# A change to a kernel

A Trainium2 kernel in raw Bass. Each change is traced through the code before it is run; then its result is given, and at the end why.

## The inputs

The reference program's inputs, by name, type and shape:

~~~text
L0_attn_x: float32 [2, 4096, 512]
L0_attn_Wq: float32 [512, 512]
L0_attn_Wk: float32 [512, 512]
L0_attn_Wv: float32 [512, 512]
L0_attn_Wa: float32 [512, 16]
L0_attn_ba: float32 [16]
L0_attn_Wb: float32 [512, 16]
L0_attn_bb: float32 [16]
L0_attn_Wg: float32 [512, 512]
L0_attn_Wo: float32 [512, 512]
L0_attn_g_norm: float32 [512]
L0_ffn_slot_init: float32 [64, 512]
L0_ffn_slot_scale: float32 [64, 1]
L0_ffn_w1: float32 [256, 1024]
L0_ffn_b1: float32 [256]
L0_ffn_w2: float32 [64, 256]
L0_ffn_b2: float32 [64]
L0_ffn_gru_wih: float32 [1536, 512]
L0_ffn_gru_whh: float32 [1536, 512]
L0_ffn_gru_bih: float32 [1536]
L0_ffn_gru_bhh: float32 [1536]
L0_ffn_wv: float32 [512, 512]
L0_ffn_bv: float32 [512]
L0_ffn_wo: float32 [512, 512]
L0_ffn_bo: float32 [512]
L0_ffn_tau: float32 [1]
~~~

## The kernel

This version passes the check below. Parts that the changes do not touch are left out, as marked.

~~~python
import numpy as np
import concourse.bass as bass
from concourse import mybir
from concourse.alu_op_type import AluOpType as ALU
from contextlib import ExitStack
f32 = mybir.dt.float32
i32 = mybir.dt.int32
ACT = mybir.ActivationFunctionType
AX = mybir.AxisListType
B, T, D = 2, 4096, 512
H, HD = 16, 32
NS, HID = 64, 256
P = 128
KC = D // P
NT = T // P
CH = 32
NC = P // CH
BIG = -3.0e38
def build(nc, x, Wq, Wk, Wv, Wa, ba, Wb, bb, Wg, Wo, g_norm, slot_init, slot_scale, w1, b1, w2, b2,
          wih, whh, bih, bhh, wv, bv, wo, bo, tau, out):
    ctx = ExitStack()
    with ctx:
        def sb(name, cols, dt=f32):
            return ctx.enter_context(nc.sbuf_tensor(name, [P, cols], dt))
        def sem(name):
            return ctx.enter_context(nc.semaphore(name))
        def sem2(name):
            return [sem(f"{name}{b}") for b in range(B)]
        x2_dram = nc.dram_tensor("x2_scratch", (B, NT, P, D), f32, kind="Internal").ap()
# ... lines 30 to 36 stand in the diff
        w_ab = sb("w_ab", KC * 2 * H)
# ... lines 38 to 44 stand in the diff
        hs = sb("hs", D)
        ident = sb("ident", P)
        ones = sb("ones", P)
        before = sb("before", P)
        upto = sb("upto", P)
        after = sb("after", P)
# ... lines 51 to 57 left out
        h_bias = sb("h_bias", 2)
        gcol = sb("gcol", KC)
        sv = sb("sv", D)
# ... lines 61 to 67 stand in the diff
        xn = [sb(f"xn{b}", D) for b in range(B)]
        xnT = [sb(f"xnT{b}", D) for b in range(B)]
        kn = [sb(f"kn{b}", D) for b in range(B)]
        qs = [sb(f"qs{b}", D) for b in range(B)]
        scr = [sb(f"scr{b}", D) for b in range(B)]
        vk = [sb(f"vk{b}", 2 * D) for b in range(B)]
        gate = [sb(f"gate{b}", D) for b in range(B)]
# ... lines 75 to 87 stand in the diff
        outer = sb("outer", 256)
        sm = [sb(f"sm{b}", 352) for b in range(B)]
        def heads(t, n=1):
            return t[:, 0:n * D].rearrange("p (h e) -> p h e", h=H)
# ... lines 92 to 102 left out
            at += n
        lgt = [sb(f"lgt{b}", 3 * NS) for b in range(B)]
# ... lines 105 to 113 stand in the diff
        A = [AB[b][:, 0:512] for b in range(B)]
        Bk = [AB[b][:, 512:1024] for b in range(B)]
        ld = sem("ld")
        ring_in = [sem(f"ring_in{r}") for r in range(4)]
        wt_ps, wt_ev = sem("wt_ps"), sem("wt_ev")
        gh_ps, gh_ev = sem("gh_ps"), sem("gh_ev")
        set_pe, set_dve, set_pool, ready = sem("set_pe"), sem("set_dve"), sem("set_pool"), sem("ready")
        dve_own, pool_own, act_own = sem("dve_own"), sem("pool_own"), sem("act_own")
# ... lines 122 to 135 stand in the diff
        mid_pe, mid_act, mid_dve = sem("mid_pe"), sem("mid_act"), sem("mid_dve")
        block = ctx.enter_context(nc.Block())
        def stand_alone(e):
            e.sem_inc(carriers, 1)
        class Own:
            def __init__(self, e, sm_):
                self.e, self.sem, self.base, self.n = e, sm_, 0, 0
            def __call__(self, ins):
                ins.then_inc(self.sem, 1)
                self.n += 1
                self.e.wait_ge(self.sem, self.base + self.n)
# ... lines 147 to 159 left out
        rings = [kn[0], kn[1], qs[0], qs[1]]
        tps = [A[0], A[1], Bk[0], Bk[1]]
# ... lines 162 to 171 stand in the diff
            kind, r = jobs[j][3]
            if kind == "w1":
                return w1T[:, :].rearrange("p (k n) -> p k n", k=KC)[:, :, r * P:(r + 1) * P]
# ... lines 175 to 181 left out
        LD = 16 * 20
        b1c = ss[0]
# ... lines 184 to 190 stand in the diff
        def ring_user(j, n):
            seen = 0
            for jj in range(NJ):
                if jobs[jj][0] is not None:
                    if seen == n - 4:
                        return jj + 1
# ... lines 197 to 204 stand in the diff
                pe.wait_ge(gh_ev, r - 1)
            for k in range(KC):
                last = mm(C[r % 2][:, 0:P], hsT[:, k * P:(k + 1) * P], whh_ring[r % 2][:, k * P:(k + 1) * P],
                          start=(k == 0), stop=(k == KC - 1))
            last.then_inc(gh_ps, 1)
# ... lines 210 to 232 stand in the diff
                last.then_inc(mid_pe, 1)
# ... lines 234 to 246 stand in the diff
            def load(dst, src):
                sp.dma_start(dst, src, allow_slow_non_contiguous=True).then_inc(ld, 16)
            load(hs[0:NS, :], slot_init)
# ... lines 250 to 271 left out
            for j in range(NJ):
# ... lines 273 to 276 left out
                src, rows, cols, _ = jobs[j]
# ... lines 278 to 285 left out
            def load_x(src, n, i, free):
                for b in range(B):
                    if free is not None:
                        sp.wait_ge(free[b], i)
                    sp.dma_start(xin[b][:, :], src[b, bass.ds(n, 1), :, :].rearrange("o p d -> (o p) d"))\
                        .then_inc(xin_in[b], 16)
            def store_at(m, n, count):
                sp.wait_ge(aT, count)
# ... lines 294 to 308 stand in the diff
            def load_at(m, n):
                sp.dma_start(aT_in[:, :], at_dram[m][bass.ds(n, 1), :, :].rearrange("o p d -> (o p) d"))\
# ... lines 311 to 314 left out
            def step_sp(n, j, m, more):
                if n is not None:
                    for b in range(B):
                        sp.wait_ge(S["nn"][b], both(n, b))
                        sp.dma_start(n_dram[b, :, :, :].rearrange("h p t -> p h t"), heads(nn[b])).then_inc(n_out, 16)
                    sp.wait_ge(n_out, 32 * n)
                    sp.dma_start(nblk[:, :], n_dram.rearrange("b h (c s) t -> (b h c) (s t)", s=CH)).then_inc(n_in, 16)
                    sp.wait_ge(inv, n)
# ... lines 323 to 329 stand in the diff
                    store_at(1, j - 1, j + NT)
            for b in range(B):
                sp.dma_start(xin[b][:, :], x_t[b, 0, :, :]).then_inc(xin_in[b], 16)
# ... lines 333 to 337 left out
            step_sp(NT - 1, NT - 2, NT, False)
            step_sp(NT, NT - 1, None, False)
# ... lines 340 to 348 stand in the diff
            for b in range(B):
                sp.dma_start(xin[b][:, :], x2_dram[b, 0, :, :]).then_inc(xin_in[b], 16)
            sp.dma_start(aT_in[:, :], at_dram[1][0, :, :]).then_inc(at_in, 16)
# ... lines 352 to 357 left out
            for b in range(B):
                sp.wait_ge(S["x1"][b], 2 * NT)
                sp.dma_start(out_t[b, NT - 1, :, :], xc[b][:, :]).then_inc(x2_st[b], 16)
# ... lines 361 to 363 left out
        def _(pe):
            mm, tr = nc.tensor.matmul, nc.tensor.transpose
            pe.wait_ge(set_pool, 1)
            for j in range(NJ):
                src, rows, cols, (kind, r) = jobs[j]
                if kind == "hs":
                    pe.wait_ge(set_dve, 1)
                    buf = hs
                else:
                    n = ring_no(j)
                    pe.wait_ge(ring_in[n % 4], 16 * (n // 4 + 1))
                    buf = rings[n % 4]
# ... lines 376 to 386 left out
            mm(C[0][:, :], aT_in[0:NS, :], hs[0:NS, :], start=True, stop=True).then_inc(set_pe, 1)
            for k in range(KC):
                if k >= 2:
                    pe.wait_ge(set_dve, 1 + k)
# ... lines 391 to 393 left out
            pe.wait_ge(set_dve, 7)
            for e in range(KC):
                last = mm(C[0][:, :], xin[0][:, e * P:(e + 1) * P], woT_at(e), start=(e == 0), stop=(e == KC - 1))
            last.then_inc(set_pe, 1)
            def transpose_to(dst, src):
# ... lines 399 to 419 stand in the diff
                                      xnT[b][:, k * P:(k + 1) * P], start=(k == 0), stop=(k == KC - 1))
                    last.then_inc(S["h_ps"][b], 1)
            def route_logits(n):
                for b in range(B):
                    pe.wait_ge(S["hT"][b], n)
                    for j2 in range(2):
# ... lines 426 to 454 stand in the diff
                    last = mm(dst, xnT[b][:, k * P:(k + 1) * P], w_kvqg[:, (k * 4 + m) * D:(k * 4 + m + 1) * D],
                              start=(k == 0), stop=(k == KC - 1))
# ... lines 457 to 464 left out
            def first_xT(m):
                for b in range(B):
                    pe.wait_ge(S["xn"][b], m)
                    transpose_to(C[b], xn[b]).then_inc(S["xT_ps"][b], 1)
            def step_pe(n, j, m):
                if n is not None:
                    for b in range(B):
# ... lines 472 to 493 stand in the diff
                        project(b, 2, C[b][:, :]).then_inc(S["q_ps"][b], 1)
                if j is not None:
# ... lines 496 to 510 stand in the diff
                        project(b, 1, C[b][:, :]).then_inc(S["v_ps"][b], 1)
                    for b in range(B):
                        pe.wait_ge(S["la"][b], both(n, b))
                        if j is not None:
                            pe.wait_ge(S["qg"][b], both(j, b))
# ... lines 516 to 519 left out
                        project(b, 3, C[b][:, :]).then_inc(S["g_ps"][b], 1)
                    for b in range(B):
                        pe.wait_ge(S["rhsd"][b], both(n, b))
                        mm(Bk[b][:, :], after[:, :], dr[b][:, :], start=True, stop=True).then_inc(S["dec_ps"][b], 1)
                if j is not None:
                    for b in range(B):
                        if n is not None:
                            pe.wait_ge(S["gate"][b], n)
                        stand_alone(pe)
# ... lines 529 to 543 stand in the diff
                            if c == 0:
                                pe.wait_ge(S["qg"][b], both(j, b))
                            pe.wait_ge(S["scp"][b], NC * (j - 1) + c + 1)
# ... lines 547 to 557 left out
                    for b in range(B):
                        if n is not None:
                            pe.wait_ge(S["nn"][b], both(n, b))
                        pe.wait_ge(S["y3"][b], j)
                        transpose_to(A[b], qs[b]).then_inc(S["yT_ps"][b], 1)
                    for b in range(B):
                        pe.wait_ge(S["yT"][b], j)
                        for k in range(KC):
                            last = mm(Bk[b][:, :], xnT[b][:, k * P:(k + 1) * P], w_out[:, k * D:(k + 1) * D],
                                      start=(k == 0), stop=(k == KC - 1))
                        last.then_inc(S["wo_ps"][b], 1)
# ... lines 569 to 581 stand in the diff
            with pe.Fori(1, NT - 1) as i:
                step_pe(i + 1, i, i + 2)
# ... lines 584 to 593 left out
        def _(sc):
            act = nc.scalar.activation
            own = Own(sc, act_own)
            for j in range(0, NJ):
                src, rows, cols, (kind, r) = jobs[j]
                sc.wait_ge(wt_ps, j + 1)
                if kind == "whh" and r >= 2:
                    sc.wait_ge(gh_ps, r - 1)
# ... lines 602 to 607 left out
                else:
                    act(dest(j), view, ACT.Copy).then_inc(wt_ev, 1)
# ... lines 610 to 618 stand in the diff
                        last = act(hT[b][:, j * P:(j + 1) * P], Bk[b][:, j * P:(j + 1) * P], ACT.Gelu, bias=h_bias[:, j:j + 1])
                    last.then_inc(S["hT"][b], 1)
            def route_exp(n):
# ... lines 622 to 634 stand in the diff
                    move(xnT[b][:, :], C[b][:, :], m, S["xT_ps"][b], S["xnT"][b])
            def move_state(j, b, c):
                sc.wait_ge(S["s_ps"][b], NC * (j - 1) + c)
                act(ss[b][CH * c:CH * (c + 1), :], ST[b][CH * c:CH * (c + 1), :], ACT.Copy).then_inc(S["scp"][b], 1)
            def step_act(n, j, m):
# ... lines 640 to 642 left out
                if n is not None:
                    for b in range(B):
                        sc.wait_ge(S["k_ps"][b], n)
                        act(scr[b][:, :], C[b][:, :], ACT.Square).then_inc(S["ksq"][b], 1)
                    for b in range(B):
                        sc.wait_ge(S["zi"][b], n)
# ... lines 649 to 655 stand in the diff
                        act(qs[b][:, :], C[b][:, :], ACT.Copy)
                        sc.wait_ge(S["ssk"][b], n)
                        act(scr[b][:, :], C[b][:, :], ACT.Square).then_inc(S["q_ev"][b], 1)
                    for b in range(B):
                        sc.wait_ge(S["ez"][b], both(n, b))
                        act(s(b, "ln"), s(b, "ez")[:, 0:H], ACT.Ln, bias=1.0).then_inc(S["ln"][b], 1)
                    for b in range(B):
                        move(heads(vk[b], 2)[:, :, 0:HD], C[b][:, :].rearrange("p (h e) -> p h e", h=H), n,
                             S["v_ps"][b], S["v_ev"][b])
# ... lines 665 to 671 stand in the diff
                    for b in range(B):
                        sc.wait_ge(S["dec_ps"][b], n)
                        act(dr[b][:, :], Bk[b][:, :], ACT.Exp).then_inc(S["draw"][b], 1)
                if j is not None:
# ... lines 676 to 678 left out
                    for b in range(B):
                        sc.wait_ge(S["yq"][b], j)
                        act(scr[b][:, :], kn[b][:, :], ACT.Square, accum_out=s(b, "ys")).then_inc(S["ysq"][b], 1)
                    for b in range(B):
                        move(xnT[b][:, :], A[b][:, :], j, S["yT_ps"][b], S["yT"][b])
                    for b in range(B):
# ... lines 685 to 696 stand in the diff
                step_act(i + 1, i, i + 2)
            step_act(NT, NT - 1, None)
# ... lines 699 to 701 left out
        def _(pl):
# ... lines 703 to 711 left out
            def rstd(b, n, bn, rs):
# ... lines 713 to 793 left out
            base = own.n
# ... lines 795 to 802 left out
        def _(ve):
            v = nc.vector
            tt, ts, stt = v.tensor_tensor, v.tensor_scalar, v.scalar_tensor_tensor
            own = Own(ve, dve_own)
            ve.wait_ge(ld, LD)
            own(ts(hs[:, :], hs[:, :], ssc, None, ALU.mult))
            own(v.memset(aT_in[:, :], 1.0 / NS))
# ... lines 810 to 818 stand in the diff
            own(ts(b2s[:, :], b2s[:, :], itau[:, :], None, ALU.mult))
            for k in range(KC):
                own(ts(w_out[:, k * D:(k + 1) * D], w_out[:, k * D:(k + 1) * D], gcol[:, k:k + 1], 0.5, ALU.mult, ALU.mult))
# ... lines 822 to 856 left out
            ve.wait_ge(set_dve, 2 + KC)
            v.memset(ST[0][:, :], 0.0)
            own(v.memset(ST[1][:, :], 0.0))
            ve.nop().then_inc(set_dve, 1)
# ... lines 861 to 865 left out
            ve.nop().then_inc(ready, 1)
            def moments(b, src, bn):
# ... lines 868 to 886 stand in the diff
                    ve.wait_ge(S["lg_ps"][b], n)
                    own(stt(lg, Bk[b][:, HID:HID + NS], itau[:, :], b2s[:, :], ALU.mult, ALU.add))
                    stand_alone(ve)
                    own(v.max(s(b, "top"), lg))
                    ts(s(b, "negm"), s(b, "top")[:, 0:1], -1.0, None, ALU.mult).then_inc(S["top"][b], 1)
                    stand_alone(ve)
                    own(v.match_replace(out=rep, in_to_replace=s(b, "top"), in_values=lg, imm_value=BIG))
                    own(tt(rep, lg, rep, ALU.not_equal))
            def route_weights(n):
                for b in range(B):
                    e, al = lgt[b][:, 2 * NS:3 * NS], alpha[:, b * NS:(b + 1) * NS]
                    ve.wait_ge(S["ex"][b], n)
                    own(tt(lgt[b][:, 0:NS], e, lgt[b][:, NS:2 * NS], ALU.mult))
                    own(v.tensor_reduce(s(b, "den"), lgt[b][:, 0:NS], AX.X, ALU.add))
                    own(v.reciprocal(s(b, "rden"), s(b, "den")))
# ... lines 902 to 945 stand in the diff
                for b in range(B):
                    ve.wait_ge(S["ffn_ps"][b], m)
                    ve.wait_ge(xin_in[b], 16 * (m + NT))
                    if held:
                        ve.wait_ge(S["xhold"][b], both(m - 1, b))
                    tt(xc[b][:, :], xin[b][:, :], C[b][:, :], ALU.add).then_inc(S["x1"][b], 1)
                    ve.wait_ge(S["x1"][b], m)
                    moments(b, xc[b][:, :], S["bn"][b])
                for b in range(B):
                    ve.wait_ge(S["rs"][b], both(m, b))
                    ts(xn[b][:, :], xc[b][:, :], s(b, "mv")[:, 0:1], s(b, "rstd"), ALU.subtract, ALU.mult)\
                        .then_inc(S["xn"][b], 1)
            def invert(n, first, last):
                if n is None:
                    return
                if first == 0:
                    ve.wait_ge(eye_set, n)
                    ve.wait_ge(n_in, 16 * n)
                N = nblk[:, :].rearrange("p (s t) -> p s t", s=CH)
                Y = yblk[:, :].rearrange("p (r t) -> p r t", r=CH)
                for s_ in range(first, last):
                    rows, cols = s_ + 1, CH - 1 - s_
                    o = outer[:, 0:rows * cols].rearrange("p (r t) -> p r t", r=rows)
                    own(tt(o, Y[:, 0:rows, s_:s_ + 1].to_broadcast([P, rows, cols]),
                           N[:, s_:s_ + 1, s_ + 1:CH].to_broadcast([P, rows, cols]), ALU.mult))
                    ins = tt(Y[:, 0:rows, s_ + 1:CH], Y[:, 0:rows, s_ + 1:CH], o, ALU.subtract)
                    if s_ < CH - 2:
                        own(ins)
                    else:
                        ins.then_inc(inv, 1)
            def step_dve(n, j, m):
# ... lines 977 to 1031 left out
                if j is not None:
# ... lines 1033 to 1039 left out
                    for b in range(B):
                        ve.wait_ge(S["ysq"][b], both(j, b))
                        ts(s(b, "yv"), s(b, "ys"), 1.0 / D, 1e-5, ALU.mult, ALU.add).then_inc(S["yv"][b], 1)
                    for b in range(B):
                        ve.wait_ge(S["yrs"][b], both(j, b))
                        ve.wait_ge(S["ghold"][b], both(j, b))
                        stt(qs[b][:, :], kn[b][:, :], s(b, "yr"), gateh[b][:, :], ALU.mult, ALU.mult).then_inc(S["y3"][b], 1)
                invert(n, 10, 20)
                if j is not None:
                    for b in range(B):
# ... lines 1050 to 1064 stand in the diff
            base1 = own.n
            with ve.Fori(1, NT - 1) as i:
                own.base, own.n = base1 + PER * (i - 1), 0
# ... lines 1068 to 1102 left out
~~~

## The check

Each version is built for the chip and then run in the instruction-level simulator with its race detector on. The run must end, and the outputs must be finite and agree with the reference within bounds. A version can fail by a data race, a semaphore race, a deadlock, NaN or inf, wrong values, a read of memory that it has not written, or a refusal by the build. The simulator fills memory that was never written with NaN and refuses most reads of bytes that still belong to an earlier tile.

## Change 1, to the kernel above

~~~diff
--- before.py
+++ after.py
@@ -30,7 +30,8 @@
         at_dram = [nc.dram_tensor(f"alphaT_scratch{m}", (NT, P, P), f32, kind="Internal").ap() for m in range(2)]
         n_dram = nc.dram_tensor("n_scratch", (B, H, P, CH), f32, kind="Internal").ap()
         y_dram = nc.dram_tensor("y_scratch", (B, H, P, CH), f32, kind="Internal").ap()
-        wih_dram = nc.dram_tensor("wihT_scratch", (6, P, 2 * D), f32, kind="Internal").ap()
+        wih_dram = nc.dram_tensor("wihT_scratch", (P, 12 * D), f32, kind="Internal").ap()
+        vo_dram = nc.dram_tensor("voT_scratch", (P, KC * D), f32, kind="Internal").ap()
         x_t = x.rearrange("b (n p) d -> b n p d", p=P)
         out_t = out.rearrange("b (n p) d -> b n p d", p=P)
         w_kvqg = sb("w_kvqg", KC * 4 * D)
@@ -38,7 +39,6 @@
         w_out = sb("w_out", KC * D)
         w1T = sb("w1T", KC * HID)
         w2T = sb("w2T", 2 * NS)
-        voT = sb("voT", KC * D)
         gh = sb("gh", 3 * D)
         bih_n = sb("bih_n", D)
         bvo = sb("bvo", D)
@@ -61,7 +61,7 @@
         alpha = sb("alpha", B * NS)
         aT_in = sb("aT_in", P)
         aT_out = sb("aT_out", P)
-        slotacc = [sb(f"slotacc{b}", KC * NS + NS) for b in range(B)]
+        slotacc = sb("slotacc", D + 1)
         xin = [sb(f"xin{b}", D) for b in range(B)]
         xc = [sb(f"xc{b}", D) for b in range(B)]
         xh = [sb(f"xh{b}", D) for b in range(B)]
@@ -75,13 +75,13 @@
         gateh = [sb(f"gateh{b}", D) for b in range(B)]
         dr = [sb(f"dr{b}", D) for b in range(B)]
         dm = [sb(f"dm{b}", H * (HD + 1)) for b in range(B)]
-        uw = [sb(f"uw{b}", 2 * D) for b in range(B)]
+        u = [sb(f"u{b}", D) for b in range(B)]
+        bd = [sb(f"bd{b}", H * P) for b in range(B)]
         kqT = [sb(f"kqT{b}", 2 * D) for b in range(B)]
         qg = [sb(f"qg{b}", 2 * D) for b in range(B)]
         qa = [sb(f"qa{b}", 2 * D) for b in range(B)]
         nn = [sb(f"nn{b}", D) for b in range(B)]
         pk = [sb(f"pk{b}", 2 * D) for b in range(B)]
-        yy = [sb(f"yy{b}", D) for b in range(B)]
         ss = [sb(f"ss{b}", D) for b in range(B)]
         nblk = sb("nblk", CH * CH)
         yblk = sb("yblk", CH * CH)
@@ -105,9 +105,10 @@
         def s(b, name):
             o, n = SMALL[name]
             return sm[b][:, o:o + n]
+        voT = bd[0]
         D33 = [dm[b][:, :].rearrange("p (h e) -> p h e", h=H) for b in range(B)]
         hT = [kn[b][:, 0:2 * P] for b in range(B)]
-        rx = qs
+        rx = [xn, qs]
         AB = [ctx.enter_context(nc.psum_tensor(f"AB{b}", [P, 1024], f32)) for b in range(B)]
         C = [ctx.enter_context(nc.psum_tensor(f"C{b}", [P, 512], f32)) for b in range(B)]
         ST = [ctx.enter_context(nc.psum_tensor(f"ST{b}", [P, 512], f32)) for b in range(B)]
@@ -122,14 +123,14 @@
         xin_in, at_in, x2_st, at_st = sem2("xin_in"), sem("at_in"), sem2("x2_st"), sem("at_st")
         each = ("ffn_ps x1 bn xn xT_ps xnT k_ps v_ps ab_ps q_ps g_ps ssk kn v_ev qsq ssq q_ev "
                 "zi gate e4 dec_ps draw d33 gram_ps s_ps scp y_ps yq "
-                "y3 yT_ps yT x2 rbn rrs rxn rxT_ps rxnT h_ps hT lg_ps top ex al sl_ps sacc").split()
+                "y3 yT_ps yT x2 rbn rrs rxn rxT_ps rxnT h_ps hT lg_ps top ex al").split()
         shared = ("uw qg wo_ps ksq rs rk rq ez ln la be tanh rhsd cum_ps kd kqt kp qaT yv yrs ysq nn gq_ps "
-                  "uw_ps y1_ps xhold ghold rqh").split()
+                  "uw_ps kbd y1_ps xhold ghold rqh").split()
         S = {n: sem2(n) for n in each}
         S.update({n: [sem(n)] * B for n in shared})
         def both(i, b):
             return 2 * i - 1 + b
-        aT_ps, aT = sem("aT_ps"), sem("aT")
+        sl_ps, sacc, aT_ps, aT = sem("sl_ps"), sem("sacc"), sem("aT_ps"), sem("aT")
         n_out, n_in, y_out, y_in = sem("n_out"), sem("n_in"), sem("y_out"), sem("y_in")
         eye_set, inv, wih_st, wih_in = sem("eye_set"), sem("inv"), sem("wih_st"), sem("wih_in")
         carriers = sem("carriers")
@@ -162,10 +163,13 @@
         woT = vk[0]
         hsT = gate[0]
         whh_ring = [gate[1], dr[0]]
-        wih_region = [uw[0], uw[1], kqT[0], kqT[1], qg[0], qg[1]]
+        wih_region = [(kqT[0], 2), (kqT[1], 2), (qg[0], 2), (qg[1], 2), (bd[1], 4)]
         def wihT_at(k, j):
             n = 3 * k + j
-            return wih_region[n // 2][:, (n % 2) * D:(n % 2 + 1) * D]
+            for buf, cols in wih_region:
+                if n < cols:
+                    return buf[:, n * D:(n + 1) * D]
+                n -= cols
         def woT_at(k):
             return (vk[0], vk[1])[k // 2][:, (k % 2) * D:(k % 2 + 1) * D]
         def dest(j):
@@ -184,7 +188,7 @@
         wvn = [pk[k // 2][:, (k % 2) * D:(k % 2 + 1) * D] for k in range(KC)]
         w1b = [nblk[:, 0:D], nblk[:, D:2 * D]]
         bhh_t, bih_t = (yblk, xnT[0]), (qa[1], xnT[1])
-        bv_c, bo_t = ss[1], yy[1]
+        bv_c, bo_t = ss[1], u[1]
         mean_t, prod_t = scr[0], scr[1]
         ssc = sm[0][:, 0:1]
         taut = sm[0][:, 1:2]
@@ -197,8 +201,8 @@
                     seen += 1
         def ring_no(j):
             return sum(1 for jj in range(j) if jobs[jj][0] is not None)
-        def slot_sum_cols(b):
-            return AB[b][:, 0:KC * NS + NS]
+        def diagonal(b, c):
+            return bd[b][CH * c:CH * (c + 1), :].rearrange("p (h m) -> p h m", h=H)[:, :, CH * c:CH * (c + 1)]
         def gh_part(pe, mm, r, j):
             pe.wait_ge(wt_ev, HSJ + 2 + r)
             if r >= 2:
@@ -210,23 +214,27 @@
         giT, gr, gz, gn, ht, hTT = kn[0], qs[0], qs[1], gate[0], gate[1], kn[1]
         NMID = 4
         def mid(e, m):
-            o_pe, o_act, o_dve = 3 * m, 4 * m, 7 * m
+            o_pe, o_act, o_dve = 4 * m, 5 * m, 7 * m
             if e is nc.tensor:
                 mm, tr = nc.tensor.matmul, nc.tensor.transpose
                 e.wait_ge(mid_dve, o_dve + 1)
+                e.wait_ge(aT, NT * (m + 1))
+                for k in range(KC):
+                    last = tr(Bk[0][:, k * P:(k + 1) * P], ht[:, k * P:(k + 1) * P], ident[:, :])
+                last.then_inc(mid_pe, 1)
+                e.wait_ge(mid_act, o_act + 1)
                 if m == 1:
-                    e.wait_ge(wih_in, 16 * 6)
+                    e.wait_ge(wih_in, 16 * (len(wih_region) + 1))
                 for j, dst in enumerate((A[0], A[1], C[0])):
                     for k in range(KC):
                         last = mm(dst[:, :], giT[:, k * P:(k + 1) * P], wihT_at(k, j),
                                   start=(k == 0), stop=(k == KC - 1))
                 last.then_inc(mid_pe, 1)
                 e.wait_ge(mid_dve, o_dve + 6)
-                e.wait_ge(aT, NT * (m + 1))
                 for k in range(KC):
                     last = tr(Bk[0][:, k * P:(k + 1) * P], ht[:, k * P:(k + 1) * P], ident[:, :])
                 last.then_inc(mid_pe, 1)
-                e.wait_ge(mid_act, o_act + 4)
+                e.wait_ge(mid_act, o_act + 5)
                 for k in range(KC):
                     last = mm(Bk[1][:, :], hTT[:, k * P:(k + 1) * P], voT[:, k * D:(k + 1) * D],
                               start=(k == 0), stop=(k == KC - 1))
@@ -234,13 +242,15 @@
                 e.wait_ge(mid_dve, o_dve + 7)
             elif e is nc.scalar:
                 act = nc.scalar.activation
+                e.wait_ge(mid_pe, o_pe + 1)
+                act(giT[:, :], Bk[0][:, :], ACT.Copy).then_inc(mid_act, 1)
                 e.wait_ge(mid_dve, o_dve + 2)
                 act(gr[:, :], gr[:, :], ACT.Sigmoid).then_inc(mid_act, 1)
                 e.wait_ge(mid_dve, o_dve + 3)
                 act(gz[:, :], gz[:, :], ACT.Sigmoid).then_inc(mid_act, 1)
                 e.wait_ge(mid_dve, o_dve + 4)
                 act(gn[:, :], gn[:, :], ACT.Tanh).then_inc(mid_act, 1)
-                e.wait_ge(mid_pe, o_pe + 2)
+                e.wait_ge(mid_pe, o_pe + 3)
                 act(hTT[:, :], Bk[0][:, :], ACT.Copy).then_inc(mid_act, 1)
         @block.sync
         def _(sp):
@@ -294,15 +304,22 @@
                 sp.dma_start(at_dram[m][bass.ds(n, 1), :, :].rearrange("o p d -> (o p) d"), aT_out[:, :])\
                     .then_inc(at_st, 16)
             sp.wait_ge(wt_ev, HSJ)
-            for r in range(6):
-                sp.dma_start(wih_dram[r, :, :], wih_region[r][:, :]).then_inc(wih_st, 16)
+            n = 0
+            for buf, cols in wih_region:
+                sp.dma_start(wih_dram[:, n * D:(n + cols) * D], buf[:, :]).then_inc(wih_st, 16)
+                n += cols
+            sp.wait_ge(set_dve, 2 + KC)
+            sp.dma_start(vo_dram, voT[:, :]).then_inc(wih_st, 16)
             sp.wait_ge(ready, 1)
             for b in range(B):
                 sp.dma_start(xin[b][:, :], x_t[b, 0, :, :]).then_inc(xin_in[b], 16)
-            with sp.Fori(1, NT) as i:
-                load_x(x_t, i, i, S["rxn"])
+            load_x(x_t, 1, 1, S["rxn"])
+            load_x(x_t, 2, 2, S["rxn"])
+            with sp.Fori(1, NT - 2) as i:
+                load_x(x_t, i + 2, i + 2, S["rxn"])
                 store_at(0, i - 1, i)
-            store_at(0, NT - 1, NT)
+            for n in range(NT - 2, NT + 1):
+                store_at(0, n - 1, n)
             for b in range(B):
                 sp.wait_ge(S["rxn"][b], NT)
             sp.wait_ge(at_st, 16 * NT)
@@ -323,7 +340,9 @@
                     sp.dma_start(y_dram.rearrange("b h (c s) t -> (b h c) (s t)", s=CH), yblk[:, :]).then_inc(y_out, 16)
                     sp.wait_ge(y_out, 16 * n)
                     for b in range(B):
-                        sp.dma_start(heads(yy[b]), y_dram[b, :, :, :].rearrange("h p t -> p h t")).then_inc(y_in, 16)
+                        for c in range(NC):
+                            sp.dma_start(diagonal(b, c), y_dram[b, :, CH * c:CH * (c + 1), :].rearrange("h p t -> p h t"))\
+                                .then_inc(y_in, 16)
                 if more:
                     prefetch(m)
                 if j is not None:
@@ -340,9 +359,12 @@
             step_sp(None, NT, None, False)
             for b in range(B):
                 sp.wait_ge(S["y_ps"][b], NT)
-            sp.wait_ge(wih_st, 16 * 6)
-            for r in range(6):
-                sp.dma_start(wih_region[r][:, :], wih_dram[r, :, :]).then_inc(wih_in, 16)
+            sp.wait_ge(wih_st, 16 * (len(wih_region) + 1))
+            n = 0
+            for buf, cols in wih_region:
+                sp.dma_start(buf[:, :], wih_dram[:, n * D:(n + cols) * D]).then_inc(wih_in, 16)
+                n += cols
+            sp.dma_start(voT[:, :], vo_dram).then_inc(wih_in, 16)
             for b in range(B):
                 sp.wait_ge(x2_st[b], 16 * NT)
             sp.wait_ge(at_st, 32 * NT)
@@ -399,21 +421,17 @@
                 for k in range(KC):
                     last = tr(dst[:, k * P:(k + 1) * P], src[:, k * P:(k + 1) * P], ident[:, :])
                 return last
-            def route_xT(j, n):
+            def route_xT(j, n, dst, src):
                 for b in range(B):
                     pe.wait_ge(S["rxn"][b], n)
                     if j is not None:
                         pe.wait_ge(S["yT"][b], j)
-                    else:
-                        pe.wait_ge(S["sacc"][b], n - 1)
-                    transpose_to(A[b], rx[b]).then_inc(S["rxT_ps"][b], 1)
+                    transpose_to(dst[b], src[b]).then_inc(S["rxT_ps"][b], 1)
             def route_hidden(j, n):
                 for b in range(B):
                     pe.wait_ge(S["rxnT"][b], n)
                     if j is not None:
                         pe.wait_ge(S["x2"][b], j)
-                    elif b == 0:
-                        pe.wait_ge(aT, n - 1)
                     for j2 in range(2):
                         for k in range(KC):
                             last = mm(Bk[b][:, j2 * P:(j2 + 1) * P], w1T[:, k * HID + j2 * P:k * HID + (j2 + 1) * P],
@@ -426,29 +444,38 @@
                         last = mm(Bk[b][:, HID:HID + NS], hT[b][:, j2 * P:(j2 + 1) * P], w2T[:, j2 * NS:(j2 + 1) * NS],
                                   start=(j2 == 0), stop=(j2 == 1))
                     last.then_inc(S["lg_ps"][b], 1)
-            def route_slots(n):
+            def route_slots(j, n, src):
+                if j is None:
+                    pe.wait_ge(sacc, n - 1)
+                    pe.wait_ge(aT, n - 1)
                 for b in range(B):
                     pe.wait_ge(S["al"][b], n)
-                    for k in range(KC):
-                        mm(A[b][:, k * NS:(k + 1) * NS], rx[b][:, k * P:(k + 1) * P], alpha[:, b * NS:(b + 1) * NS],
-                           start=True, stop=True)
-                    mm(A[b][:, KC * NS:(KC + 1) * NS], ones[:, :], alpha[:, b * NS:(b + 1) * NS], start=True, stop=True)\
-                        .then_inc(S["sl_ps"][b], 1)
+                    al = alpha[:, b * NS:(b + 1) * NS]
+                    mm(A[0][b * NS:(b + 1) * NS, :], al, src[b][:, :], start=True, stop=True)
+                    last = mm(A[1][b * NS:(b + 1) * NS, 0:1], al, ones[:, 0:1], start=True, stop=True)
+                last.then_inc(sl_ps, 1)
                 tr(Bk[0][:, 3 * P:4 * P], alpha[:, :], ident[:, :]).then_inc(aT_ps, 1)
+            def pass1_pe(n, odd, more):
+                route_logits(n)
+                if more:
+                    route_xT(None, n + 1, C, rx[1 - odd])
+                    route_hidden(None, n + 1)
+                route_slots(None, n, rx[odd])
             pe.wait_ge(ready, 1)
-            with pe.Fori(1, NT + 1) as i:
-                route_xT(None, i)
-                route_hidden(None, i)
-                route_logits(i)
-                route_slots(i)
+            route_xT(None, 1, C, rx[1])
+            route_hidden(None, 1)
+            with pe.Fori(1, NT // 2) as i:
+                pass1_pe(2 * i - 1, 1, True)
+                pass1_pe(2 * i, 0, True)
+            pass1_pe(NT - 1, 1, True)
+            pass1_pe(NT, 0, False)
             mid(pe, 0)
             def h32(t, c, h, w, o, n):
                 return t[CH * c:CH * (c + 1), h * w + o:h * w + o + n]
-            def cells(dst, dw, lhs, lw, lo, rhs, rw, ro, n):
+            def blocks(b, rhs):
                 for h in range(H):
-                    for c in range(NC):
-                        last = mm(h32(dst, c, h, dw, 0, n), h32(lhs, c, h, lw, lo, CH), h32(rhs, c, h, rw, ro, n),
-                                  start=True, stop=True)
+                    last = mm(AB[b][:, h * 2 * HD:(h + 1) * 2 * HD], bd[b][:, h * P:(h + 1) * P],
+                              rhs[:, h * 2 * HD:(h + 1) * 2 * HD], start=True, stop=True)
                 return last
             def project(b, m, dst):
                 for k in range(KC):
@@ -472,22 +499,21 @@
                         pe.wait_ge(S["xnT"][b], n)
                         project(b, 0, C[b][:, :]).then_inc(S["k_ps"][b], 1)
                         if j is not None:
-                            pe.wait_ge(S["sacc"][b], j + NT - 1)
+                            pe.wait_ge(sacc, j + NT - 1)
                         for k in range(KC):
                             last = mm(A[b][:, 0:2 * H], xnT[b][:, k * P:(k + 1) * P], w_ab[:, k * 2 * H:(k + 1) * 2 * H],
                                       start=(k == 0), stop=(k == KC - 1))
                         last.then_inc(S["ab_ps"][b], 1)
                 if j is not None:
                     pe.wait_ge(aT, j + NT - 1)
-                    pe.wait_ge(y_in, 32 * j)
+                    pe.wait_ge(y_in, 16 * B * NC * j)
                     for b in range(B):
                         pe.wait_ge(S["kp"][b], both(j, b))
                         if n is not None:
                             pe.wait_ge(S["zi"][b], n)
                         else:
-                            pe.wait_ge(S["sacc"][b], j + NT - 1)
-                        stand_alone(pe)
-                        cells(AB[b], 2 * HD, yy[b], HD, 0, vk[b], 2 * HD, 0, 2 * HD).then_inc(S["uw_ps"][b], 1)
+                            pe.wait_ge(sacc, j + NT - 1)
+                        blocks(b, vk[b]).then_inc(S["uw_ps"][b], 1)
                 if n is not None:
                     for b in range(B):
                         pe.wait_ge(S["kn"][b], n)
@@ -496,15 +522,14 @@
                     for b in range(B):
                         pe.wait_ge(S["uw"][b], both(j, b))
                         pe.wait_ge(S["kd"][b], both(j, b))
-                        stand_alone(pe)
-                        cells(AB[b], 2 * HD, uw[b], 2 * HD, HD, pk[b], 2 * HD, 0, 2 * HD).then_inc(S["gq_ps"][b], 1)
+                        blocks(b, pk[b]).then_inc(S["gq_ps"][b], 1)
                         pe.wait_ge(S["scp"][b], NC * (j - 1) + 1)
                         stand_alone(pe)
                         for c in range(NC):
                             o = CH * ((c + 1) % NC)
                             for h in range(H):
                                 mm(ST[b][o:o + CH, h * HD:(h + 1) * HD], h32(pk[b], c, h, 2 * HD, HD, HD),
-                                   h32(uw[b], c, h, 2 * HD, 0, HD), start=(h == 0), stop=False, skip_group_check=True)
+                                   h32(u[b], c, h, HD, 0, HD), start=(h == 0), stop=False, skip_group_check=True)
                 if n is not None:
                     for b in range(B):
                         pe.wait_ge(S["q_ev"][b], n)
@@ -529,15 +554,15 @@
                         for h in range(H):
                             for c in range(NC):
                                 last = mm(h32(C[b], c, h, HD, 0, HD), h32(pk[b], c, h, 2 * HD, 0, CH),
-                                          h32(uw[b], c, h, 2 * HD, 0, HD), start=(h == 0), stop=False, skip_group_check=True)
+                                          h32(u[b], c, h, HD, 0, HD), start=(h == 0), stop=False, skip_group_check=True)
                         last.then_inc(S["y1_ps"][b], 1)
                 if n is not None:
                     for b in range(B):
                         pe.wait_ge(S["kqt"][b], both(n, b))
+                        pe.wait_ge(S["kbd"][b], both(n, b))
                         pe.wait_ge(S["e4"][b], n)
                         pe.wait_ge(S["draw"][b], n)
-                        stand_alone(pe)
-                        cells(AB[b], 2 * HD, kqT[b], 2 * HD, 0, kqT[b], 2 * HD, 0, 2 * HD).then_inc(S["gram_ps"][b], 1)
+                        blocks(b, kqT[b]).then_inc(S["gram_ps"][b], 1)
                 if j is not None:
                     for c in range(NC):
                         for b in range(B):
@@ -569,13 +594,13 @@
                 if m is not None:
                     first_ffn(m, "gate" if j is None else "yq", n if j is None else j)
                 if j is not None:
-                    route_xT(j, j + NT)
+                    route_xT(j, j + NT, A, qs)
                     route_hidden(j, j + NT)
+                    route_logits(j + NT)
                 if m is not None:
                     first_xT(m)
                 if j is not None:
-                    route_logits(j + NT)
-                    route_slots(j + NT)
+                    route_slots(j, j + NT, qs)
             first_ffn(1, None, 0)
             first_xT(1)
             step_pe(1, None, 2)
@@ -610,9 +635,10 @@
             def move(dst, src, n, ps, done):
                 sc.wait_ge(ps, n)
                 act(dst, src, ACT.Copy).then_inc(done, 1)
-            def route_moves(n):
-                for b in range(B):
-                    move(xnT[b][:, :], A[b][:, :], n, S["rxT_ps"][b], S["rxnT"][b])
+            def route_move_x(n, src):
+                for b in range(B):
+                    move(xnT[b][:, :], src[b][:, :], n, S["rxT_ps"][b], S["rxnT"][b])
+            def route_gelu(n):
                 for b in range(B):
                     sc.wait_ge(S["h_ps"][b], n)
                     for j in range(2):
@@ -622,13 +648,20 @@
                 for b in range(B):
                     sc.wait_ge(S["top"][b], n)
                     act(lgt[b][:, 2 * NS:3 * NS], lgt[b][:, 0:NS], ACT.Exp, bias=s(b, "negm")).then_inc(S["ex"][b], 1)
+            def route_aT(n):
                 sc.wait_ge(aT_ps, n)
                 sc.wait_ge(at_st, 16 * (n - 1))
                 act(aT_out[:, :], Bk[0][:, 3 * P:4 * P], ACT.Copy).then_inc(aT, 1)
             sc.wait_ge(ready, 1)
-            with sc.Fori(1, NT + 1) as i:
-                route_moves(i)
+            route_move_x(1, C)
+            route_gelu(1)
+            with sc.Fori(1, NT) as i:
+                route_move_x(i + 1, C)
                 route_exp(i)
+                route_gelu(i + 1)
+                route_aT(i)
+            route_exp(NT)
+            route_aT(NT)
             mid(sc, 0)
             def move_first(m):
                 for b in range(B):
@@ -649,7 +682,10 @@
                         act(s(b, "ez"), s(b, "zi"), ACT.Exp).then_inc(S["ez"][b], 1)
                 if j is not None:
                     for b in range(B):
-                        move(uw[b][:, 0:2 * D], AB[b][:, :], both(j, b), S["uw_ps"][b], S["uw"][b])
+                        sc.wait_ge(S["uw_ps"][b], both(j, b))
+                        for c in range(NC):
+                            act(diagonal(b, c), heads(AB[b], 2)[CH * c:CH * (c + 1), :, HD:2 * HD], ACT.Copy)
+                        act(heads(u[b]), heads(AB[b], 2)[:, :, 0:HD], ACT.Copy).then_inc(S["uw"][b], 1)
                 if n is not None:
                     for b in range(B):
                         sc.wait_ge(S["q_ps"][b], n)
@@ -665,7 +701,12 @@
                     for b in range(B):
                         sc.wait_ge(S["cum_ps"][b], both(n, b))
                         act(s(b, "e4"), A[b][:, 0:4 * H], ACT.Exp).then_inc(S["e4"][b], 1)
-                    for b in range(B):
+                        sc.wait_ge(S["kqt"][b], both(n, b))
+                        if j is not None:
+                            sc.wait_ge(S["gq_ps"][b], both(j, b))
+                        for c in range(NC):
+                            last = act(diagonal(b, c), heads(kqT[b], 2)[CH * c:CH * (c + 1), :, 0:HD], ACT.Copy)
+                        last.then_inc(S["kbd"][b], 1)
                         sc.wait_ge(S["g_ps"][b], n)
                         sc.wait_ge(S["ssq"][b], n)
                         act(scr[b][:, :], C[b][:, :], ACT.Tanh, scale=0.5).then_inc(S["tanh"][b], 1)
@@ -685,12 +726,14 @@
                         sc.wait_ge(S["x2"][b], j)
                         sc.dma_start(x2_dram[b, bass.ds(j - 1, 1), :, :].rearrange("o p d -> (o p) d"), xh[b][:, :])\
                             .then_inc(x2_st[b], 16)
-                    route_moves(j + NT)
+                    route_move_x(j + NT, A)
+                    route_gelu(j + NT)
                 if m is not None:
                     move_first(m)
                 if j is not None:
                     route_exp(j + NT)
-            sc.wait_ge(wih_st, 16 * 6)
+                    route_aT(j + NT)
+            sc.wait_ge(wih_st, 16 * (len(wih_region) + 1))
             move_first(1)
             step_act(1, None, 2)
             with sc.Fori(1, NT - 1) as i:
@@ -810,9 +853,7 @@
             ve.nop().then_inc(set_dve, 1)
             v.memset(ones[:, :], 1.0)
             v.memset(half[:, :], -0.5)
-            for b in range(B):
-                v.memset(ST[b][:, :], 0.0)
-                own(v.memset(slotacc[b][:, :], 0.0))
+            own(v.memset(slotacc[:, :], 0.0))
             own(stt(sm[0][:, 2:3], taut, -1.0, taut, ALU.mult, ALU.max))
             own(ts(sm[0][:, 3:4], sm[0][:, 2:3], 0.1, None, ALU.add))
             own(v.reciprocal(itau[:, :], sm[0][:, 3:4]))
@@ -868,19 +909,17 @@
                 own(v.bn_stats(s(b, "stats"), src))
                 stand_alone(ve)
                 v.bn_aggr(s(b, "mv"), s(b, "stats")).then_inc(bn, 1)
-            def route_normalise(src, n):
-                for b in range(B):
-                    if src is xin:
-                        ve.wait_ge(xin_in[b], 16 * n)
-                    else:
-                        ve.wait_ge(S["x2"][b], n - NT)
-                    stand_alone(ve)
-                    moments(b, src[b][:, :], S["rbn"][b])
-                for b in range(B):
-                    ve.wait_ge(S["sl_ps"][b], n - 1)
-                    ve.wait_ge(S["rrs"][b], n)
-                    ts(rx[b][:, :], src[b][:, :], s(b, "mv")[:, 0:1], s(b, "rstd"), ALU.subtract, ALU.mult)\
-                        .then_inc(S["rxn"][b], 1)
+            def route_moments(n, src, b):
+                if src is xin:
+                    ve.wait_ge(xin_in[b], 16 * n)
+                else:
+                    ve.wait_ge(S["x2"][b], n - NT)
+                stand_alone(ve)
+                moments(b, src[b][:, :], S["rbn"][b])
+            def route_normalise(n, src, dst, b):
+                ve.wait_ge(S["rrs"][b], n)
+                ts(dst[b][:, :], src[b][:, :], s(b, "mv")[:, 0:1], s(b, "rstd"), ALU.subtract, ALU.mult)\
+                    .then_inc(S["rxn"][b], 1)
             def route_top(n):
                 for b in range(B):
                     lg, rep = lgt[b][:, 0:NS], lgt[b][:, NS:2 * NS]
@@ -902,44 +941,56 @@
                     ve.wait_ge(aT_ps, n - 1)
                     ts(al, lgt[b][:, 0:NS], s(b, "rden"), None, ALU.mult).then_inc(S["al"][b], 1)
             def route_sums(n):
-                for b in range(B):
-                    ve.wait_ge(S["sl_ps"][b], n)
-                    tt(slotacc[b][:, :], slotacc[b][:, :], slot_sum_cols(b), ALU.add).then_inc(S["sacc"][b], 1)
+                ve.wait_ge(sl_ps, n)
+                tt(slotacc[:, 0:D], slotacc[:, 0:D], A[0][:, :], ALU.add)
+                tt(slotacc[:, D:D + 1], slotacc[:, D:D + 1], A[1][:, 0:1], ALU.add).then_inc(sacc, 1)
+            def pass1_dve(n, odd, more):
+                route_top(n)
+                if more:
+                    for b in range(B):
+                        route_moments(n + 2, xin, b)
+                route_weights(n)
+                route_sums(n)
+                if more:
+                    for b in range(B):
+                        route_normalise(n + 2, xin, rx[odd], b)
             ROUTE = 2 * (1 + 1 + 1 + 1 + 1 + 3)
+            for n in (1, 2):
+                for b in range(B):
+                    if n == 2:
+                        ve.wait_ge(S["rxn"][b], 1)
+                    route_moments(n, xin, b)
+                    route_normalise(n, xin, rx[n % 2], b)
             base0 = own.n
-            with ve.Fori(1, NT + 1) as i:
-                own.base, own.n = base0 + ROUTE * (i - 1), 0
-                route_normalise(xin, i)
-                route_top(i)
-                route_weights(i)
-                route_sums(i)
-                assert own.n == ROUTE
-            own.base, own.n = 0, base0 + ROUTE * NT
+            with ve.Fori(1, NT // 2) as i:
+                own.base, own.n = base0 + 2 * ROUTE * (i - 1), 0
+                pass1_dve(2 * i - 1, 1, True)
+                pass1_dve(2 * i, 0, True)
+                assert own.n == 2 * ROUTE
+            own.base, own.n = 0, base0 + 2 * ROUTE * (NT // 2 - 1)
+            pass1_dve(NT - 1, 1, False)
+            pass1_dve(NT, 0, False)
             def mid_dve_part(m):
-                o_pe, o_act = 3 * m, 4 * m
-                for b in range(B):
-                    ve.wait_ge(S["sacc"][b], NT * (m + 1))
-                    ws = slotacc[b][:, KC * NS:(KC + 1) * NS]
-                    own(ts(ws, ws, 1e-8, None, ALU.add))
-                    own(v.reciprocal(lgt[b][:, 0:NS], ws))
-                    own(tt(giT[:, :].rearrange("p (k n) -> p k n", k=KC)[:, :, b * NS:(b + 1) * NS],
-                           slotacc[b][:, 0:KC * NS].rearrange("p (k n) -> p k n", k=KC),
-                           lgt[b][:, 0:NS].unsqueeze(1).to_broadcast([P, KC, NS]), ALU.mult))
-                    own(v.memset(slotacc[b][:, :], 0.0))
+                o_pe, o_act = 4 * m, 5 * m
+                ve.wait_ge(sacc, NT * (m + 1))
+                own(ts(s(0, "den"), slotacc[:, D:D + 1], 1e-8, None, ALU.add))
+                own(v.reciprocal(s(0, "rden"), s(0, "den")))
+                own(ts(ht[:, :], slotacc[:, 0:D], s(0, "rden"), None, ALU.mult))
+                own(v.memset(slotacc[:, :], 0.0))
                 ve.nop().then_inc(mid_dve, 1)
-                ve.wait_ge(mid_pe, o_pe + 1)
+                ve.wait_ge(mid_pe, o_pe + 2)
                 tt(gr[:, :], A[0][:, :], gh[:, 0:D], ALU.add).then_inc(mid_dve, 1)
                 tt(gz[:, :], A[1][:, :], gh[:, D:2 * D], ALU.add).then_inc(mid_dve, 1)
                 own(tt(gn[:, :], C[0][:, :], bih_n[:, :], ALU.add))
-                ve.wait_ge(mid_act, o_act + 1)
+                ve.wait_ge(mid_act, o_act + 2)
                 own(tt(gr[:, :], gr[:, :], gh[:, 2 * D:3 * D], ALU.mult))
                 tt(gn[:, :], gn[:, :], gr[:, :], ALU.add).then_inc(mid_dve, 1)
-                ve.wait_ge(mid_act, o_act + 3)
+                ve.wait_ge(mid_act, o_act + 4)
                 own(tt(gr[:, :], hs[:, :], gn[:, :], ALU.subtract))
                 own(tt(gz[:, :], gz[:, :], gr[:, :], ALU.mult))
                 own(tt(ht[:, :], gn[:, :], gz[:, :], ALU.add))
                 ve.nop().then_inc(mid_dve, 2)
-                ve.wait_ge(mid_pe, o_pe + 3)
+                ve.wait_ge(mid_pe, o_pe + 4)
                 stt(sv[:, :], Bk[1][:, :], 0.5, bvo[:, :], ALU.mult, ALU.add).then_inc(mid_dve, 1)
             mid_dve_part(0)
             def first_x1(m, held):
@@ -1050,15 +1101,24 @@
                         ve.wait_ge(S["wo_ps"][b], both(j, b))
                         ve.wait_ge(S["xhold"][b], both(j, b))
                         tt(xh[b][:, :], xh[b][:, :], Bk[b][:, :], ALU.add).then_inc(S["x2"][b], 1)
-                    route_normalise(xh, j + NT)
-                invert(n, 20, CH - 1)
+                    for b in range(B):
+                        route_moments(j + NT, xh, b)
+                    for b in range(B):
+                        route_normalise(j + NT, xh, qs, b)
                 if m is not None:
                     first_x1(m, True)
+                invert(n, 20, 24)
                 if j is not None:
                     route_top(j + NT)
                     route_weights(j + NT)
+                invert(n, 24, 28)
+                if j is not None:
                     route_sums(j + NT)
-            ve.wait_ge(wih_st, 16 * 6)
+                invert(n, 28, CH - 1)
+            ve.wait_ge(wih_st, 16 * (len(wih_region) + 1))
+            for b in range(B):
+                v.memset(bd[b][:, :], 0.0)
+                own(v.memset(ST[b][:, :], 0.0))
             first_x1(1, False)
             step_dve(1, None, 2)
             PER = ROUTE + 2 * 8 + 2 * (CH - 1) - 1
~~~

### Trace

1. The diff, in order.
- Scratch: `wih_dram` becomes `(P, 12 * D)`; `vo_dram` is new.
- SBUF: `voT` becomes an alias of `bd[0]`; `slotacc` becomes one `D + 1` tile; `uw` becomes `u`; `yy` goes; `bd` (2048 columns per batch) arrives; `rx = [xn, qs]`.
- Semaphores: `sl_ps` and `sacc` become single; `kbd` is new.
- `wih_region` holds five buffers; `bo_t` moves to `u[1]`; `diagonal` is added.
- `mid`: a transpose of `ht` into `Bk[0]` and an ACT copy to `giT` are added; strides become 4 and 5.
- SP: new save and restore of weights, new `load_x` schedule, `y_in` loads into diagonals.
- PE: `route_xT` takes a destination, `route_hidden` loses its `aT` wait, slots go to `A[0]`/`A[1]`, pass 1 is software-pipelined, and `cells` becomes `blocks`.
- ACT: pass 1 is pipelined, and diagonals are written.
- DVE: route pieces are split, the `bd` memset is added, and `invert` is cut into 20-24-28-31.

2. Space. Removed: voT 8192, slotacc 2560, uw 8192, yy 4096, which is 23040 bytes. Added: slotacc 2052, u 4096, bd 16384, which is 22532. The total drops by 508 bytes.

3. Weight save and restore. The `wih_region` widths are 2+2+2+2+4 = 12 blocks of `D`, matching n = 3k+j in 0..11. Stores number 5 + 1 = 6, so `wih_st` reaches 96, and `16 * (len(wih_region) + 1)` is 96. DVE waits for 96 before `v.memset(bd[b][:, :], 0.0)`, and `mid_dve_part(0)` already waited `mid_pe` 4, after PE's last `voT` read. For m == 1, SP waits `y_ps` NT, after the last `blocks(b, pk[b])` on PE, and PE waits `wih_in` 96. The lines writing `voT` in setup are left out; SP's wait on `set_dve` 2 + KC equals the count DVE itself awaits before continuing. Nothing printed contradicts it.

4. `mid` counts. PE increments: giT transposes 1, gate matmuls 2, hTT transposes 3, output 4. ACT: giT 1, gr 2, gz 3, gn 4, hTT 5. DVE waits `mid_act` +2 and +4 and `mid_pe` +2 and +4. DVE's own increments: 1, 2, 3, 4, then 2 more to 6, then 7. These agree.

5. Pass 1 SBUF buffers. Tile 1 sits in rx[1] = qs, tile 2 in rx[0] = xn. At n = 1, PE transposes rx[0] (tile 2) and multiplies rx[1] (tile 1). DVE writes tile 3 into rx[1] after `ve.wait_ge(sl_ps, n)` in `route_sums(1)`, which closes the overwrite. The last trip pair is n = 61, 62 under `Fori(1, NT // 2)` (i to 15) only for NT = 64; here NT = 32, so the loop ends at n = 30, and 31 and 32 follow. `more` on DVE at n = 30 produces tile 32. This agrees.

6. SP loads. `load_x(x_t, 1, 1, ...)` loads tile 2 after rxn 1. At i = 1 of the loop, tile 4 loads after rxn 3, which needs `sl_ps` 1 and no store. The last i is 29, loading index 31. Stores 0..28 are in the loop, 29..31 after. No cycle appears.

7. Slot matmul. Output `A[0][b * NS:(b + 1) * NS, :]` is 64 partitions by 512 columns, one bank, starting at 0 or 64. Each `start=True` clears only the written quadrants, so b = 1 spares b = 0. `A[1]` is likewise. Legal.

8. PSUM banks in pass 1. `Bk[b] = AB[b][:, 512:1024]` is exactly one 2 KiB bank. It holds hidden in columns 0:256, logits in 256:320, and for b = 0 alphaT in 384:512. By the Trainium skill's PSUM page, two engines must be kept apart by bank and quadrant, disjoint columns included. In the old code, hidden(n+1) followed `rxn` n+1, which DVE issued after `route_sums(n)`, and b = 0 also had `pe.wait_ge(aT, n - 1)`. Do the new orders retain this?

9. Run n = 1. PE: `route_logits(1)` writes `Bk[b][:, HID:HID + NS]` and increments `lg_ps`. DVE then reads that in `own(stt(lg, Bk[b][:, HID:HID + NS], ...))`. PE meanwhile runs `route_xT(None, 2, C, rx[0])`, whose wait `rxn` 2 was met in the DVE prologue. ACT's `route_move_x(2, C)` waits only for `rxT_ps` 2 and stands before `route_exp(1)`, so it does not depend on `top` 1. It raises `rxnT` 2, and PE's `route_hidden(None, 2)` writes `Bk[b][:, 0:256]`. With j None, no other wait remains. Nothing orders DVE's logits read of tile 1 against this write: same bank, all four quadrants. For b = 1 DVE first works through max, match_replace and not_equal of b = 0, so the overlap is easy to reach.

10. Does another chain close it? PE's next DVE-related wait is `S["al"][b]` inside `route_slots`, after the hidden matmuls. The `sacc` and `aT` waits also stand there. No earlier line closes it. In a middle trip, n = 15, `rxn` 16 comes from DVE's normalise at the end of n = 14, which precedes `route_top(15)`; the gap is the same. At n = 32, `more` is False and the gap is absent.

11. A second pair on `Bk[0]`: ACT order is exp(n), gelu(n+1), aT(n). PE's `tr(Bk[0][:, 3 * P:4 * P], alpha...)` waits `al` n, which follows exp(n) but not gelu(n+1). ACT's gelu reads `Bk[0][:, 0:256]` at that point. Unordered. A third: PE `route_logits(n+1)` waits `hT` n+1, which precedes ACT's `aT(n)` read of the same bank. Also unordered.

12. Would C be at risk? `route_xT` to C for n+1 follows PE's own wait `rxnT` n, ACT's last read of C. Closed.

13. Pass 2. `route_hidden` with j set waits `x2`, after DVE's read of Bk. `route_logits` now comes before `first_xT`, which writes C only. Slots wait `al`, after gelu and top. Ordered.

14. `kbd`: ACT waits `kqt` and `gq_ps` before overwriting diagonals, and PE's gram waits `kbd`. The diagonal DMA for y follows `inv` n; gram's read must precede it, and `nn` derives from gram. `y_in` counts 2·4·16 = 128 per step, matching `16 * B * NC * j`. The lines producing `kqt` are left out, so a cycle with `tanh` cannot be judged.

15. Weighing. The SBUF buffers, counts and weight reload close. The pipelining of pass 1 removed the ordering between DVE's logits read and PE's next hidden write to the same bank, and left two more unordered pairs between PE and ACT. The columns are disjoint, so values could survive if only bytes were compared; that is the main doubt. The forecast is a data race of the PSUM bank kind, met first in pass 1 around tile 1.

Verdict before the run: it fails with a data race (chance of passing: 30 in 100).

### Result

The version failed with a data race.

~~~text
PsumBankConflict: PSUM bank conflict (core 0): PE WRITE(AB0) and the earlier DVE READ(AB0) both use PSUM bank 1, partitions 0-31, and nothing orders them: the earlier instruction is DVE instruction #71 and engine PE is only synchronized with DVE instructions through #70.
Prior Instruction I-4447 : DVE TensorScalarPtr wait:S[lg_ps0]>=R[DVE_tmp_4444] out=[dt.float32@lgt0_set:[[192, 128], [1, 64]]] in=[dt.float32@AB0_set+768:[[1024, 128], [1, 64]], dt.float32@itau_set:[[1, 128], [1, 1]], dt.float32@b2s_set:[[64, 128], [1, 64]]] op0=AluOpType.mult reverse0=False op1=AluOpType.add reverse1=False apply_transpose=False is_tensor_scalar_addr=False is_scalar_tensor_tensor=True is_tensor_tensor_scan=False negate_second_output=False  update:S[dve_own]++1
Current Instruction I-725 :  PE Matmult wait:S[rxnT0]>=R[PE_tmp_704] out=[dt.float32@AB0_set+512:[[1024, 128], [1, 128]]] in=[dt.float32@xnT0_set:[[512, 128], [1, 128]], dt.float32@w1T_set:[[1024, 128], [1, 128]]] start_tensor_calc=True stop_tensor_calc=False tile_size=(128, 128) tile_position=(0, 0) 
~~~

## Trying a fix

Step 9 found it: the DVE read of AB0 (I-4447, `lg_ps0`) meets the `route_hidden` write I-725, gated only by `rxnT0`, in bank 1. A repair needs `top` before that write; step 11's two pairs need `hT` before the transpose and `aT` before the logits.

~~~diff
--- before.py
+++ after.py
@@ -457,8 +457,12 @@
                 tr(Bk[0][:, 3 * P:4 * P], alpha[:, :], ident[:, :]).then_inc(aT_ps, 1)
             def pass1_pe(n, odd, more):
+                pe.wait_ge(aT, n - 1)
                 route_logits(n)
                 if more:
                     route_xT(None, n + 1, C, rx[1 - odd])
+                    for b in range(B):
+                        pe.wait_ge(S["top"][b], n)
                     route_hidden(None, n + 1)
+                    pe.wait_ge(S["hT"][0], n + 1)
                 route_slots(None, n, rx[odd])
             pe.wait_ge(ready, 1)
~~~

`top` n follows both logits reads, `hT` n + 1 follows the gelu read, and `aT` n - 1 follows the alphaT read, so pass 1 accesses to each `Bk` bank are ordered. No cycle appears: PE has already issued logits n before the first wait, hidden n + 1 before the second, and slots n - 1 before the third. No count or space changes. Pass 2, with its left-out `kqt` lines and the diagonals, was never reached and is the main risk. Chance of passing: 69 in 100.

The patched version passed the check.

The run confirms that pass 1 is free of the reported conflict and that pass 2 holds; the patched version was not run on a chip. The patch cures the fault and keeps the pipeline. It gives up overlap: both batches' hidden matmuls wait for both `top` counts, which come after the logits reads and the maxima. The `hT` and `aT` waits were not run alone. The `aT` wait in `route_slots` is now redundant.

## Why change 1 failed

In the kernel before the change, DVE issued `rxn` n+1 after tile n's `route_top`, so the chain through `rxnT` covered the logits read.

The deciding rule is the message's, and the Trainium skill's PSUM page agrees: two engines must be ordered per bank and quadrant, even on disjoint columns. That page measures such overlap as `PSUM_COLLISION` with mostly wrong data for the reader, so a run on a chip would be at fault whenever the two accesses overlap.

The trace in hindsight. The forecast was right, and step 9 decided it.

Two side remarks are false. Step 5: "n = 61, 62 ... (i to 15) only for NT = 64" mixes two cases; NT = 64 gives i to 31, while NT = 32 gives i to 15 and n to 30, as it then says. Step 10: "PE's next DVE-related wait is `S["al"][b]`" has the order wrong, since `pe.wait_ge(sacc, n - 1)` comes first; the step names that wait afterwards, and both stand after the hidden matmuls.

Step 11's two extra pairs hold in the code; no run reported them, and the patched version orders both. Step 15's doubt over disjoint columns is settled by the message. Step 14 rested on left-out lines for `kqt` and `nn`; the patched version passed with those lines unchanged.

To carry over. When a loop is software-pipelined so that one engine starts tile n+1 early, list every PSUM bank and quadrant it writes and find the wait that follows each other engine's tile n access to the same bank and quadrant, disjoint columns included. A semaphore that used to carry that order may now be signalled before the read.
